# A change to a kernel

A Trainium2 kernel in raw Bass. Each change is traced through the code before it is run; then its result is given, and at the end why.

## The inputs

From the reference program:

~~~python
kernel_name = 'mk_adj_ffn_d1_adj_r2_d91a1e'
~~~

The reference program's inputs, by name, type and shape:

~~~text
x: float32 [1354, 512]
adj: float32 [1354, 1354]
L0_gnn_adj_scaling_factor: float32 []
L0_gnn_weight: float32 [512, 512]
L0_gnn_wgt_alpha: float32 []
L0_gnn_act_alpha: float32 []
L0_gnn_act_alpha2: float32 []
L0_ffn_Wr: float32 [512, 4]
L0_ffn_br: float32 [4]
L0_ffn_ln_g: float32 [4, 512]
L0_ffn_ln_b: float32 [4, 512]
L0_ffn_W_attn: float32 [4, 512, 1536]
L0_ffn_b_attn: float32 [4, 1536]
L0_ffn_W_proj: float32 [4, 512, 512]
L0_ffn_b_proj: float32 [4, 512]
~~~

## The kernel

This version passes the check below. Parts that the changes do not touch are left out, as marked.

~~~python
import concourse.bass as bass
from concourse import mybir
from contextlib import ExitStack
F32 = mybir.dt.float32
F16 = mybir.dt.float16
ALU = mybir.AluOpType
ACT = mybir.ActivationFunctionType
AXX = mybir.AxisListType.X
N, D, E, H = 1354, 512, 4, 16
HD = D // H
P = 128
T = -(-N // P)
TW = [min(P, N - P * t) for t in range(T)]
NP = T * P
QW = 512
NB = -(-N // QW)
BW = [min(QW, N - QW * c) for c in range(NB)]
BT = [list(range(4 * c, min(4 * c + 4, T))) for c in range(NB)]
C = D // P
KC = E * C
G = D // P
HG = P // HD
# ... lines 23 to 28 stand in the diff
LATE = 99512
EPS = 1e-5
MAGIC = 1.5 * 2.0 ** 23
XS = 2.0 ** -10
AS = 2.0 ** 6
MS = 2.0 ** 6
BIG = 2.0 ** 15
SCALE = HD ** -0.5
ROWS = [(c, r) for c in range(NB) for r in BT[0] + (BT[1] if c else []) + (BT[2] if c > 1 else [])]
NR = len(ROWS)
MAXP = [(t, p) for t in range(T) for p in range(t // 4 + 1)]
NM = len(MAXP)
NPC = NM + NB
VSTEPS = NB
# ... lines 43 to 47 left out
def pieces_of(k):
# ... lines 49 to 51 left out
    if k >= PRE:
        j, s = divmod(k - PRE, NR)
        if j < HG - 1:
            for p in range(NPC):
                at = p * 16 // NM if p < NM else 18 + p - NM
# ... lines 57 to 59 left out
def proj_by(k):
    total = NBLK * NMM
# ... lines 62 to 67 left out
    before = 12 * VSTEPS + 4 * (PRE - VSTEPS)
    s = min(k + 1 - PRE, SLOTS)
    return before + (total - before) * s // SLOTS
def blocks_of(k):
    return [n for n in range(NBLK) if proj_by(k - 1) < NMM * (n + 1) <= proj_by(k)]
def max_count(q):
# ... lines 74 to 83 stand in the diff
    ctx = ExitStack()
    with ctx:
        def sb(name, shape, dt):
            return ctx.enter_context(nc.sbuf_tensor(name, shape, dt))
        def sem(name):
            return ctx.enter_context(nc.semaphore(name))
        def carve(arena, at, shape, dt):
            size = 1
            for s in shape:
                size *= s
            nbytes = size * (4 if dt == F32 else 2)
            v = arena[:, at // 2:(at + nbytes) // 2]
            if dt == F32:
                v = v.bitcast(F32)
            if len(shape) == 2:
                v = v.rearrange("p (a b) -> p a b", b=shape[1])
            if len(shape) == 3:
                v = v.rearrange("p (a b c) -> p a b c", b=shape[1], c=shape[2])
            if len(shape) == 4:
                v = v.rearrange("p (a b c d) -> p a b c d", b=shape[1], c=shape[2], d=shape[3])
            return v, at + nbytes
        a_arena = sb("a_arena", [P, 2 * KC * N], F16)
        a_parts, _ = carve(a_arena, 0, [2, KC, N], F16)
        wstage = sb("wstage", [P, KC, P], F32)
        wq_part = sb("wq_part", [P, 2, KC, P], F16)
        ident32 = sb("ident32", [P, P], F32)
        ident16 = sb("ident16", [P, P], F16)
        neg_ident = sb("neg_ident", [P, P], F16)
        mask_k_over_q = sb("mask_k_over_q", [P, 2, P], F16)
        score = sb("score", [P, T, E], F32)
        score_rows = sb("score_rows", [96, N], F16)
        bias_rows = sb("bias_rows", [96, 3 * D], F16)
        bproj_rows = sb("bproj_rows", [96, D], F16)
        max_parts = sb("max_parts", [P, T, NB], F32)
        neg_max = sb("neg_max", [P, T], F32)
        neg_max16 = sb("neg_max16", [P, T], F16)
        s4 = sb("s4", [P, 4], F32)
        lnp = sb("lnp", [P, 2, KC], F32)
        br_sb = sb("br_sb", [P, E], F32)
        wr_sb = sb("wr_sb", [P, C, E], F32)
        stats = sb("stats", [P, 64], F32)
# ... lines 125 to 131 stand in the diff
        o += o % 4
        p_parts, o = carve(late, o, [4, 2, QW], F16)
        p_whole, o = carve(late, o, [2, QW], F32)
# ... lines 135 to 142 stand in the diff
        xm, o = carve(late, o, [2, D], F32)
        early = o
        x1t, o = carve(late, o, [2, D], F32)
        y_t, o = carve(late, o, [D], F32)
        xn_t, o = carve(late, o, [D], F32)
        xnT, o = carve(late, o, [2, C, QW], F32)
        assert o <= LATE, o
        xtmp, o = carve(late, early, [2, D], F32)
        stmp, o = carve(late, o, [2, D], F32)
        wraw, o = carve(late, o, [C * D], F32)
        wtmp, o = carve(late, o, [C * D], F32)
        assert o <= LATE, o
        ADJ_STAGE = 4
        adj_stage, o = carve(a_arena, 0, [ADJ_STAGE, N], F32)
        xqT, o = carve(a_arena, o, [2, C, N], F16)
        xq, o = carve(a_arena, o, [2, 2, D], F16)
        xe, o = carve(a_arena, o, [T, D], F32)
        wint, o = carve(a_arena, o, [C, D], F16)
        ones32, o = carve(a_arena, o, [P], F32)
        assert o <= 4 * KC * N, o
        wp_parts, o = carve(a_arena, 0, [2, KC, D], F16)
        ctxT, o = carve(a_arena, o, [2, 2, C, P], F16)
        x1_in, o = carve(a_arena, o, [2, D], F32)
# ... lines 166 to 173 stand in the diff
        x1_dram = nc.dram_tensor("x1_scratch", (N, D), F32, kind="Internal").ap()
        ps = ctx.enter_context(nc.psum_tensor("ps", [P, 8, QW], F32))
        def bank16(b):
            return ps[:, b, :].bitcast(F16)
        def w_part(i, part, kc):
            return wq_part[:, part, kc, :] if i == 0 else wkv_part[:, i - 1, part, kc, :]
# ... lines 180 to 204 left out
        gnn_done = sem("gnn_done")
        xm_loaded = [sem(f"xm_loaded{i}") for i in range(2)]
        x1_ready = sem("x1_ready")
        x1_stored = [sem(f"x1_stored{i}") for i in range(2)]
        xn_ready = sem("xn_ready")
        xn_transposed = sem("xn_transposed")
        xnT_ready = sem("xnT_ready")
        logits_done = sem("logits_done")
        logits_ready = sem("logits_ready")
        router_exp = sem("router_exp")
        score_ready = sem("score_ready")
        score_transposed = sem("score_transposed")
        score_rows_ready = sem("score_rows_ready")
# ... lines 218 to 225 stand in the diff
        proj_done = sem("proj_done")
        proj_hi = sem("proj_hi")
        proj_lo = sem("proj_lo")
        qk_loaded = [sem(f"qk_loaded{j}") for j in range(HG)]
# ... lines 230 to 260 left out
        def _(sp):
            for dst, src in ((s4[:, :], scal), (lnp[:, 0, :], lng), (lnp[:, 1, :], lnb),
                             (br_sb[:, :], br), (wr_sb[:, :, :], wr)):
                sp.dma_start(dst, src).then_inc(consts_loaded, 16)
            sp.dma_start(wraw, gw).then_inc(wraw_loaded, 16)
# ... lines 266 to 268 left out
            sp.dma_start(xe[:TW[-1], T - 1, :], x[P * (T - 1):N, :]).then_inc(xe_loaded[2], 16)
            for t in range(ADJ_STAGE):
                sp.dma_start(adj_stage[:TW[t], t, :], adjt[P * t:P * t + TW[t], :]).then_inc(adj_loaded[t], 16)
            for q in range(3):
                sp.dma_start(braw[32 * q:32 * q + E, 0:3 * D], ba).then_inc(biases_loaded, 16)
                sp.dma_start(braw[32 * q:32 * q + E, 3 * D:4 * D], bp).then_inc(biases_loaded, 16)
            for t in range(ADJ_STAGE, T):
                sp.wait_ge(adj_lo, t - ADJ_STAGE + 1)
                sp.dma_start(adj_stage[:TW[t], t % ADJ_STAGE, :], adjt[P * t:P * t + TW[t], :])\
                    .then_inc(adj_loaded[t % ADJ_STAGE], 16)
            for t in range(T):
                if t >= 2:
                    sp.wait_ge(x1_ready, t - 1)
                sp.dma_start(xm[:TW[t], t % 2, :], x[P * t:P * t + TW[t], :]).then_inc(xm_loaded[t % 2], 16)
                if t >= 1:
                    sp.wait_ge(x1_ready, t)
                    sp.dma_start(x1_dram[P * (t - 1):P * t, :], x1t[:, (t - 1) % 2, :])\
                        .then_inc(x1_stored[(t - 1) % 2], 16)
            sp.wait_ge(x1_ready, T)
            sp.dma_start(x1_dram[P * (T - 1):N, :], x1t[:TW[-1], (T - 1) % 2, :])\
                .then_inc(x1_stored[(T - 1) % 2], 16)
            def load_stack(j):
                for q, (part_q, part_k) in enumerate(((0, 0), (1, 0), (0, 1))):
# ... lines 292 to 297 stand in the diff
            with sp.Fori(0, G - 1) as g:
                sp.wait_ge(proj_lo, g * NBLK + 2 * NBLK)
                for j in range(HG):
# ... lines 301 to 308 stand in the diff
                sp.dma_start(x1_in[:TW[t], t % 2, :], x1_dram[P * t:P * t + TW[t], :]).then_inc(x1_loaded[t % 2], 16)
                if t >= 1:
                    sp.wait_ge(acc_ready, t)
                    sp.dma_start(out[P * (t - 1):P * t, :], acc[:, (t - 1) % 2, :])\
                        .then_inc(out_stored[(t - 1) % 2], 16)
            sp.wait_ge(acc_ready, T)
            sp.dma_start(out[P * (T - 1):N, :], acc[:TW[-1], (T - 1) % 2, :]).then_inc(out_stored[(T - 1) % 2], 16)
            for i in range(2):
                sp.wait_ge(out_stored[i], 16 * len(range(i, T, 2)))
        @block.gpsimd
        def _(pool):
# ... lines 320 to 346 left out
            def inverse_root(n, w, dst, src):
                pool.wait_ge(var_ready, n + 1)
                pool.tensor_tensor(dst, src, stats[:w, 11:12], ALU.pow).then_inc(rstd_ready, 1)
# ... lines 350 to 353 left out
            for t in range(T):
# ... lines 355 to 357 left out
                pool.tensor_tensor(xq[:TW[t], t % 2, 1], xe[:TW[t], t, :], xq[:TW[t], t % 2, 0],
                                   ALU.subtract).then_inc(xq_ready, 1)
                pool.wait_ge(adj_hi, t + 1)
                pool.tensor_tensor(adj_parts[:TW[t], 1, t, :], adj_stage[:TW[t], t % ADJ_STAGE, :],
                                   adj_parts[:TW[t], 0, t, :], ALU.subtract).then_inc(adj_lo, 1)
            def load_w(s):
                pool.dma_start(wstage[:, :, :], wa[s]).then_inc(w_loaded, 16)
            def split_w(i, s):
                pool.wait_ge(w_loaded, s * 16 + 16)
                dst = wq_part[:, :, :, :] if i == 0 else wkv_part[:, i - 1, :, :, :]
                pool.tensor_tensor(dst[:, 0], wstage[:, :, :], one[:, 0:1].unsqueeze(2).to_broadcast([P, KC, P]),
                                   ALU.mult).then_inc(w_hi, 1)
                pool.wait_ge(w_hi, s + 1)
                pool.tensor_tensor(dst[:, 1], wstage[:, :, :], dst[:, 0], ALU.subtract).then_inc(w_split, 1)
            pool.wait_ge(biases_split, 2)
            load_w(0)
            split_w(0, 0)
            for s in range(MID_STEPS):
                for m, q in ((s, 0), (s - 1, 1)):
# ... lines 377 to 402 stand in the diff
                pool.wait_ge(w_split if q == 0 else wp_split, 3 * G if q == 0 else q)
                pool.dma_start(wp_stage, wp[:, 4 * q:4 * q + 4, :]).then_inc(wp_loaded, 16)
                pool.wait_ge(wp_loaded, 16 * q + 16)
                pool.tensor_copy(wp_parts[:, 0, 4 * q:4 * q + 4, :], wp_stage).then_inc(wp_hi, 1)
                pool.wait_ge(wp_hi, q + 1)
                pool.tensor_tensor(wp_parts[:, 1, 4 * q:4 * q + 4, :], wp_stage,
                                   wp_parts[:, 0, 4 * q:4 * q + 4, :], ALU.subtract).then_inc(wp_split, 1)
        @block.scalar
        def _(act):
            act.wait_ge(gnn_scales, 1)
            for s in range(T + 3):
                if s < T:
# ... lines 415 to 418 left out
                    act.activation(xq[:w, s % 2, 0], xe[:w, s, :], ACT.Copy).then_inc(xq_hi, 1)
                    act.wait_ge(adj_scaled, s + 1)
                    act.activation(adj_parts[:w, 0, s, :], adj_stage[:w, s % ADJ_STAGE, :], ACT.Copy)\
                        .then_inc(adj_hi, 1)
                t = s - 1
                if 0 <= t < T:
                    act.wait_ge(xq_transposed, t + 1)
                    act.activation(xqT[:, :, :, P * t:P * t + TW[t]],
                                   bank16(t % 2).rearrange("p (h c n) -> p h c n", h=2, c=C)[:, :, :, :TW[t]],
                                   ACT.Copy).then_inc(xqT_ready, 1)
                t = s - 3
                if t >= 0:
                    act.wait_ge(sup_done, t + 1)
                    if t >= 2:
                        act.wait_ge(sup_read, t - 1)
                    act.activation(stmp[:TW[t], t % 2], ps[:TW[t], 2 + t % 2, :], ACT.Relu,
# ... lines 435 to 441 stand in the diff
                act.wait_ge(logits_ready, m + 1)
                act.activation(tile_stats[:TW[m], m % SR, 8:12], tile_stats[:TW[m], m % SR, 4:8], ACT.Exp,
                               bias=tile_stats[:TW[m], m % SR, 12:13],
                               accum_out=tile_stats[:TW[m], m % SR, 13:14]).then_inc(router_exp, 1)
            def rows(m):
# ... lines 447 to 491 stand in the diff
                        act.wait_ge(v_transposed, g * VSTEPS + k + 1)
                        src = bank16(6 + k % 2).rearrange("p (h t j d) -> p h t j d", h=2, t=4, j=HG)
                        full = [t for t in BT[k] if TW[t] == P]
                        ins = act.activation(v_tiles[:, full[0]:full[-1] + 1, :, 0:HD],
                                             src[:, 0, 0:len(full)], ACT.Copy)
                        if len(full) < len(BT[k]):
                            w = TW[-1]
                            ins = act.activation(v_tiles[:w, T - 1, :, 0:HD], src[:w, 0, len(full)], ACT.Copy)
                        ins.then_inc(v_hi, 1)
                    R = row_of(k)
                    if R is not None:
                        c, r = ROWS[R % NR]
                        q0, q1 = max(QW * c, P * r), QW * c + BW[c]
# ... lines 505 to 508 left out
                        act.activation(p_whole[:kw, R % 2, :q1 - q0], ps[:kw, 2 + R % 2, :q1 - q0], ACT.Exp,
                                       scale=SCALE).then_inc(exp_done, 1)
                    L = row_of(k - 1)
                    if L is not None:
                        c, r = ROWS[L % NR]
                        q0, q1 = max(QW * c, P * r), QW * c + BW[c]
# ... lines 515 to 518 left out
                        act.activation(p_parts[:kw, L % 4, 0, :q1 - q0], p_whole[:kw, L % 2, :q1 - q0],
                                       ACT.Copy).then_inc(p_hi, 1)
                    for q in pieces_of(k):
                        if q % NPC >= NM:
                            j, c = q // NPC, q % NPC - NM
                            act.wait_ge(piece_done, g * HG * NPC + q + 1)
                            act.activation(stack_q[96:97, j, QW * c:QW * c + BW[c]],
# ... lines 526 to 532 stand in the diff
                        n = len(BT[B % NB])
                        act.wait_ge(pv_row_done, g * SLOTS + L + 1)
                        if B >= 2:
                            act.wait_ge(ctx_written, g * HG * NB + B - 1)
                        whole = len([t for t in BT[B % NB] if TW[t] == P])
                        src = ps[:, 6 + B % 2, :n * VW].rearrange("p (t v) -> p t v", v=VW)
                        ins = act.activation(pv_copy[:, B % 2, :whole, :], src[:, :whole], ACT.Copy)
                        if whole < n:
                            ins = act.activation(pv_copy[:TW[-1], B % 2, whole, :], src[:TW[-1], whole], ACT.Copy)
# ... lines 542 to 545 left out
            for m in range(T):
                act.wait_ge(ctx_transposed, m + 1)
                if m >= 2:
                    act.wait_ge(out_done, E * (m - 1))
                act.activation(ctxT[:, m % 2, 0, :, :TW[m]],
                               ps[:, m % 2, :].rearrange("p (c n) -> p c n", c=C)[:, :, :TW[m]],
                               ACT.Copy).then_inc(ctxT_hi, 1)
        @block.vector
        def _(dve):
# ... lines 555 to 571 left out
            V.tensor_scalar(stats[:, 18:19], stats[:, 18:19], s4[:, 0:1], None, ALU.mult).then_inc(gnn_scales, 1)
# ... lines 573 to 593 left out
            V.tensor_tensor(stats[:, 8:9], stats[:, 6:7], stats[:, 6:7], ALU.mult).then_inc(wstat_in, 1)
            dve.wait_ge(wstat_out, 2)
            link(V.tensor_scalar(stats[:, 9:10], ps[:, 5, 0:1], 1.0 / P, stats[:, 5:6], ALU.mult, ALU.add))
            V.tensor_scalar(stats[:, 9:10], stats[:, 9:10], float(D * D) / (D * D - 1), None,
                            ALU.mult).then_inc(var_ready, 1)
# ... lines 599 to 602 left out
            V.tensor_scalar(wint.rearrange("p c n -> p (c n)"), wtmp, MAGIC, MAGIC, ALU.add,
                            ALU.subtract).then_inc(wint_ready, 1)
            dve.wait_ge(biases_loaded, 16 * 6)
            for rows_, at, n in ((bias_rows, 0, 3 * D), (bproj_rows, 3 * D, D)):
# ... lines 607 to 609 left out
                V.tensor_tensor(rows_[64:64 + E, 0:n], braw[64:64 + E, at:at + n], rows_[64:64 + E, 0:n],
                                ALU.subtract).then_inc(biases_split, 1)
# ... lines 612 to 619 left out
            def scale_adj(t):
                dve.wait_ge(adj_loaded[t % ADJ_STAGE], 16 * (t // ADJ_STAGE + 1))
                V.tensor_scalar(adj_stage[:TW[t], t % ADJ_STAGE, :], adj_stage[:TW[t], t % ADJ_STAGE, :],
                                stats[:TW[t], 20:21], None, ALU.mult).then_inc(adj_scaled, 1)
            def quantise_support(t):
# ... lines 625 to 631 left out
                V.tensor_scalar(sup_q[:w, t, :], stmp[:w, t % 2], MAGIC, None, ALU.subtract).then_inc(sup_read, 1)
# ... lines 633 to 642 left out
            def residual(m):
                w, st = TW[m], tile_stats[:TW[m], m % SR, :]
                dve.wait_ge(gnn_done, m + 1)
                dve.wait_ge(xm_loaded[m % 2], 16 * (m // 2 + 1))
                if m >= 2:
                    dve.wait_ge(x1_stored[m % 2], 16 * (m // 2))
                x1 = x1t[:w, m % 2, :]
                V.scalar_tensor_tensor(out=x1, in0=ps[:w, 2 + m % 2, :], scalar=stats[:w, 18:19],
                                       in1=xm[:w, m % 2, :], op0=ALU.mult, op1=ALU.add).then_inc(x1_ready, 1)
# ... lines 652 to 664 left out
            def layernorm_again(m):
# ... lines 666 to 669 left out
                V.tensor_scalar(xn_t[:w], y_t[:w], st[:, 20:21], st[:, 22:23], ALU.subtract,
                                ALU.mult).then_inc(xn_ready, 1)
# ... lines 672 to 674 left out
            def logits(m):
                w, st = TW[m], tile_stats[:TW[m], m % SR, :]
                dve.wait_ge(logits_done, m + 1)
                link(V.scalar_tensor_tensor(out=st[:, 4:8], in0=ps[:w, 5, 0:E], scalar=st[:, 23:24],
                                            in1=st[:, 0:4], op0=ALU.mult, op1=ALU.add))
                V.tensor_reduce(out=st[:, 12:13], in_=st[:, 4:8], axis=AXX, op=ALU.max,
                                negate=True).then_inc(logits_ready, 1)
            def router(m):
                w, st = TW[m], tile_stats[:TW[m], m % SR, :]
                dve.wait_ge(router_exp, m + 1)
                link(V.reciprocal(st[:, 19:20], st[:, 13:14]))
                link(V.tensor_scalar(score[:w, m, :], st[:, 8:12], st[:, 19:20], None, ALU.mult))
                if m >= 2:
                    dve.wait_ge(score_transposed, m - 1)
                V.tensor_copy(sc96[:w, m % 2, 64:64 + E], score[:w, m, :])
# ... lines 690 to 721 stand in the diff
                        dve.wait_ge(v_hi, g * VSTEPS + k + 1)
                        src = bank16(6 + k % 2).rearrange("p (h t j d) -> p h t j d", h=2, t=4, j=HG)
                        full = [t for t in BT[k] if TW[t] == P]
                        ins = V.tensor_copy(v_tiles[:, full[0]:full[-1] + 1, :, HD:2 * HD], src[:, 1, 0:len(full)])
                        if len(full) < len(BT[k]):
# ... lines 727 to 729 left out
                    for q in pieces_of(k):
                        j, p = divmod(q, NPC)
                        if p >= NM:
                            continue
                        t, b = MAXP[p]
                        kw = min(P * t + TW[t], QW * (b + 1)) - QW * b
                        dve.wait_ge(piece_done, g * HG * NPC + q + 1)
                        V.tensor_reduce(out=max_parts[:TW[t], t, b:b + 1], in_=ps[:TW[t], 4 + q % 2, :kw],
                                        axis=AXX, op=ALU.max).then_inc(max_read, 1)
                        if p == NM - 1:
                            dve.wait_ge(max_read, g * HG * NM + (j + 1) * NM)
                            dve.wait_ge(neg_max_ready, g * HG + j)
                            V.tensor_reduce(out=neg_max[:, :], in_=max_parts[:, :, :], axis=AXX, op=ALU.max,
                                            negate=True).then_inc(neg_max_made, 1)
                            dve.wait_ge(neg_max_made, g * HG + j + 1)
                            if j >= 1:
                                dve.wait_ge(max_row_written, g * HG * NB + NB * j)
                            w = TW[-1]
                            V.tensor_scalar(neg_max16[:, 0:T - 1], neg_max[:, 0:T - 1], 1.0 / MS, None, ALU.mult)
                            V.tensor_scalar(neg_max16[:w, T - 1:T], neg_max[:w, T - 1:T], 1.0 / MS, None,
                                            ALU.mult).then_inc(neg_max_ready, 1)
                    L = row_of(k - 1)
                    if L is not None:
                        c, r = ROWS[L % NR]
                        q0, q1 = max(QW * c, P * r), QW * c + BW[c]
                        kw = TW[r]
                        dve.wait_ge(p_hi, g * SLOTS + L + 1)
                        V.tensor_tensor(p_parts[:kw, L % 4, 1, :q1 - q0], p_whole[:kw, L % 2, :q1 - q0],
# ... lines 758 to 764 stand in the diff
                        j, c = divmod(B, NB)
                        n, t0 = len(BT[c]), BT[c][0]
                        whole = len([t for t in BT[c] if TW[t] == P])
                        parts = [(P, 0, whole)] + ([(TW[-1], whole, n)] if whole < n else [])
                        dve.wait_ge(pv_copied, g * HG * NB + B + 1)
                        dve.wait_ge(ctx_written, g * HG * NB + max(B - 1, 0))
# ... lines 771 to 777 left out
                        dve.wait_ge(pv_inv, g * HG * NB + B + 1)
                        dve.wait_ge(pv_sum, g * HG * NB + B + 1)
# ... lines 780 to 788 left out
            def split_ctx(m):
                dve.wait_ge(ctxT_hi, m + 1)
                V.tensor_tensor(ctxT[:, m % 2, 1, :, :TW[m]],
                                ps[:, m % 2, :].rearrange("p (c n) -> p c n", c=C)[:, :, :TW[m]],
                                ctxT[:, m % 2, 0, :, :TW[m]], ALU.subtract).then_inc(ctxT_lo, 1)
            split_ctx(0)
            n = 0
            for m in range(T):
# ... lines 797 to 799 left out
                dve.wait_ge(out_done, E * m + 1)
# ... lines 801 to 806 left out
                for e in range(E):
                    dve.wait_ge(acc_step, n)
                    dve.wait_ge(out_done, E * m + e + 1)
                    V.scalar_tensor_tensor(out=acc[:w, m % 2, :], in0=ps[:w, 2 + e, :],
                                           scalar=score[:w, m, e:e + 1], in1=acc[:w, m % 2, :],
                                           op0=ALU.mult, op1=ALU.add)\
                        .then_inc(acc_ready if e == E - 1 else acc_step, 1)
# ... lines 814 to 817 left out
        def _(pe):
            mm = nc.tensor.matmul
            pe.wait_ge(consts_made, N_CONSTS)
            pe.wait_ge(wstat_in, 1)
            mm(ps[:, 4, 0:2], ones32, stats[:, 2:4], start=True, stop=True).then_inc(wstat_out, 1)
            pe.wait_ge(wstat_in, 2)
            mm(ps[:, 5, 0:1], ones32, stats[:, 8:9], start=True, stop=True).then_inc(wstat_out, 1)
# ... lines 825 to 828 left out
            for s in range(T + 2):
                t = s
                if t < T:
# ... lines 832 to 835 left out
                    for part in range(2):
                        for c in range(C):
                            at = (part * C + c) * P
# ... lines 839 to 853 left out
            def aggregate(m):
# ... lines 855 to 867 left out
                ins.then_inc(gnn_done, 1)
            def transpose_xn(m):
                w = TW[m]
                pe.wait_ge(xn_ready, m + 1)
                if m >= 1:
                    pe.wait_ge(xnT_ready, m)
                for c in range(C):
                    ins = pe.transpose(ps[:, 4, P * c:P * c + w], xn_t[:w, P * c:P * c + P], ident32[:w, :w])
                ins.then_inc(xn_transposed, 1)
            def router_logits(m):
                w = TW[m]
                pe.wait_ge(xnT_ready, m + 1)
# ... lines 880 to 886 stand in the diff
                w = TW[m]
                pe.wait_ge(score_ready, m + 1)
                if m >= 1:
                    pe.wait_ge(score_rows_ready, m)
                pe.transpose(bank16(0)[0:96, 0:w], sc96[:w, m % 2, :], ident16[:w, :w])\
                    .then_inc(score_transposed, 1)
# ... lines 893 to 902 stand in the diff
                                 score[:w, m, e:e + 1].to_broadcast([w, P]), ident32[:w, :w],
# ... lines 904 to 912 stand in the diff
                    transpose_xn(s - 3)
                if 0 <= s - 4 < T:
# ... lines 915 to 944 stand in the diff
                        if k == 0:
                            pe.wait_ge(proj_lo, g * NBLK + NBLK)
                            pe.wait_ge(pv_copied, g * HG * NB)
                        if k == 2:
                            pe.wait_ge(v_hi, g * VSTEPS + 1)
                            pe.wait_ge(v_lo, g * VSTEPS + 1)
                        for part in range(2):
                            for t in BT[k]:
                                at = part * QW + P * (t % 4)
                                ins = pe.transpose(bank16(6 + k % 2)[:TW[t], at:at + P],
                                                   flat[:, part, 2, P * t:P * t + TW[t]], ident16[:, :])
                        ins.then_inc(v_transposed, 1)
                    R = row_of(k)
                    if R is not None:
# ... lines 959 to 963 left out
                        if R % NR == 0:
                            pe.wait_ge(max_row_written, g * HG * NB + NB * (j + 1))
# ... lines 966 to 974 left out
                    for q in pieces_of(k):
                        j, p = divmod(q, NPC)
                        if p == 0:
                            pe.wait_ge(qk_loaded[j], g * 96 + 96)
                        if q >= 2:
                            if (q - 2) % NPC < NM:
                                pe.wait_ge(max_read, g * HG * NM + max_count(q - 1))
                            else:
                                pe.wait_ge(max_row_written, g * HG * NB + row_count(q - 1))
                        if p < NM:
# ... lines 985 to 988 left out
                            ins = mm(ps[:w, 4 + q % 2, :kw], stack_q[0:96, j, P * t:P * t + w],
                                     stack_k[0:96, j, QW * b:QW * b + kw], start=True, stop=True)
                            if on_diagonal:
                                at = P * t - QW * b
                                ins = mm(ps[:w, 4 + q % 2, at:at + w], neg_ident[:w, :w],
                                         mask_k_over_q[:w, 0, :w], start=False, stop=True, skip_group_check=True)
                        else:
                            if p == NM:
                                pe.wait_ge(neg_max_ready, g * HG + j + 1)
                            for t in BT[p - NM]:
                                w = TW[t]
                                ins = mm(ps[0:1, 4 + q % 2, P * (t % 4):P * (t % 4) + w],
                                         neg_max16[:w, t:t + 1], ident16[:w, :w], start=True, stop=True)
# ... lines 1002 to 1008 stand in the diff
                        q0, kw = max(QW * c, P * r), TW[r]
                        B = j * NB + c
                        pe.wait_ge(p_lo, g * SLOTS + L + 1)
                        if L == 0:
                            pe.wait_ge(v_hi, g * VSTEPS + VSTEPS)
                            pe.wait_ge(v_lo, g * VSTEPS + VSTEPS)
                        if r == 0 and B >= 2:
                            pe.wait_ge(pv_copied, g * HG * NB + B - 1)
                        for t in BT[c]:
                            if t < r:
                                continue
                            for part in range(2):
                                ins = mm(ps[:TW[t], 6 + B % 2, VW * (t % 4):VW * (t % 4) + VW],
# ... lines 1022 to 1028 left out
            pe.wait_ge(ctx_written, G * HG * NB)
# ... lines 1030 to 1038 left out
            pe.wait_ge(wp_split, KC // 4)
# ... lines 1040 to 1090 left out
~~~

## The check

Each version is built for the chip and then run in the instruction-level simulator with its race detector on. The run must end, and the outputs must be finite and agree with the reference within bounds. A version can fail by a data race, a semaphore race, a deadlock, NaN or inf, wrong values, a read of memory that it has not written, or a refusal by the build. The simulator fills memory that was never written with NaN and refuses most reads of bytes that still belong to an earlier tile. The race detector takes semaphore waits and drains, with what follows from them, as order. Queue order serves between TensorE's matmuls and transposes, except in the row-tile case below; on another engine it does not order a compute instruction's write after an earlier compute instruction's read, whatever the distance. It also counts as data races, when nothing orders them, two engines on one PSUM bank and 32-partition quadrant, reads included; two matmuls from different row tiles of one tiling mode into one bank and quadrant; and two Pool instructions in which different Q7 cores both read or both write the same 16 partitions, the cores being counted from each operand's start partition. A wait on an engine's compute instruction covers its earlier compute instructions. Most reads of SBUF or PSUM bytes last written under another tensor's name are refused, padding included.

## Change 1, to the kernel above

~~~diff
--- before.py
+++ after.py
@@ -23,6 +23,7 @@
 VW = 2 * HD + 1
 NMM = 3 * KC + 1
 NBLK = 3 * NB
+RING = 4
 SR = 7
 N_CONSTS = 19
 X_LOADS = [(0, T // 2), (T // 2, T - 1)]
@@ -74,10 +75,10 @@
     return q // NPC * NM + min(q % NPC, NM)
 def row_count(q):
     return q // NPC * NB + max(q % NPC - NM, 0)
-MID_STEPS = T - 1 + 7 + 2
-def items_of(s):
-    return [(c, kc) for c in range(NB) for h in range(2) if s == BT[c][-1] + 7 + h
-            for kc in range(KC // 2 * h, KC // 2 * (h + 1))]
+MID_STEPS = T + 7
+HALVES_AT = {T: (0, 0), T + 1: (0, 1), T + 3: (1, 0)}
+TAIL = [("project", 0, 0), ("half", 1, 1), ("project", 0, 1), ("half", 2, 0), ("project", 0, 2), ("half", 2, 1)] \
+    + [("project", c, i) for c in (1, 2) for i in range(3)]
 def root_of(m, q):
     return 2 + (max(2 * m - 1, 0) if q == 0 else min(2 * m + 2, 2 * T - 1))
 def gnn_moe_attention(nc, x, adjt, scal, gw, wr, br, lng, lnb, wa, ba, wp, bp, out):
@@ -125,7 +126,10 @@
         tile_stats = sb("tile_stats", [P, SR, 24], F32)
         x_stats = sb("x_stats", [P, 2, T, 2], F32)
         late = sb("late", [P, LATE // 2], F16)
-        flat, o = carve(late, 0, [2, 3, N], F16)
+        ctx_t, o = carve(late, 0, [T, D], F32)
+        wkv_part, o = carve(late, o, [2, 2, KC, P], F16)
+        flat, o = carve(late, o, [2, 3, N], F16)
+        assert o <= 4 * T * N
         stack_q, o = carve(late, o, [HG, NP], F16)
         stack_k, o = carve(late, o, [HG, NP], F16)
         v_tiles, o = carve(late, o, [T, HG, VW], F16)
@@ -135,8 +139,6 @@
         pv_copy, o = carve(late, o, [2, 4, VW], F32)
         inv_sum, o = carve(late, o, [2, 4], F32)
         ctx_sum, o = carve(late, o, [2, 4, HD], F32)
-        ctx_t, o = carve(late, o, [T, D], F32)
-        wkv_part, o = carve(late, o, [2, 2, KC, P], F16)
         assert o <= LATE, o
         adj_parts, o = carve(late, 0, [2, T, N], F16)
         sup_q, o = carve(late, o, [T, D], F16)
@@ -166,8 +168,12 @@
         acc, o = carve(a_arena, o, [2, D], F32)
         wp_stage = wstage[:, :, :].rearrange("p a b -> p (a b)").rearrange("p (a b) -> p a b", b=D)
         braw = wstage[:, :, :].rearrange("p a b -> p (a b)")
-        u_t = braw[:, 0:2 * QW].rearrange("p (a b) -> p a b", b=QW)
-        as_t = braw[:, 2 * QW:4 * QW].rearrange("p (a b) -> p a b", b=QW)
+        u_t, o = carve(late, 0, [RING, QW], F32)
+        as_t, o = carve(late, o, [RING, QW], F32)
+        xnT_last, o = carve(late, o, [C, BW[2]], F32)
+        assert o <= 4 * T * D
+        def xnT_of(c):
+            return xnT_last if c == 2 else xnT[:, c]
         one = stats[:, 50:51]
         minus_half = sb("minus_half", [P, T], F32)
         sc96, _ = carve(a_arena, 4 * KC * N - 2 * 2 * 96, [2, 96], F16)
@@ -218,8 +224,10 @@
         score_spread = sem("score_spread")
         u_ready = sem("u_ready")
         as_ready = sem("as_ready")
-        a_hi = sem("a_hi")
-        a_lo = sem("a_lo")
+        a_hi_dve = sem("a_hi_dve")
+        a_hi_act = sem("a_hi_act")
+        a_lo_pool = sem("a_lo_pool")
+        a_lo_dve = sem("a_lo_dve")
         w_loaded = sem("w_loaded")
         w_hi = sem("w_hi")
         w_split = sem("w_split")
@@ -292,6 +300,8 @@
                     for stack, i, part in ((stack_q, 0, part_q), (stack_k, 1, part_k)):
                         sp.dma_start(stack[32 * q:32 * q + HD, j, 0:N],
                                      flat[HD * j:HD * j + HD, part, i, :]).then_inc(qk_loaded[j], 16)
+            for i in range(2):
+                sp.wait_ge(x1_stored[i], 16 * len(range(i, T, 2)))
             sp.wait_ge(proj_lo, NBLK)
             for j in range(HG):
                 load_stack(j)
@@ -301,8 +311,6 @@
                     sp.wait_ge(scores_done, g * SLOTS + (j + 1) * NR)
                     load_stack(j)
             sp.wait_ge(proj_done, G * NBLK)
-            for i in range(2):
-                sp.wait_ge(x1_stored[i], 16 * len(range(i, T, 2)))
             for t in range(T):
                 if t >= 2:
                     sp.wait_ge(acc_ready, t - 1)
@@ -377,26 +385,34 @@
                     if 0 <= m < T:
                         inverse_root(root_of(m, q), TW[m], tile_stats[:TW[m], m % SR, 22:23],
                                      tile_stats[:TW[m], m % SR, 21:22])
-                for c, kc in items_of(s):
+            def lo_parts(c, half):
+                for kc in range(half * KC // 2, (half + 1) * KC // 2, 2):
                     n = KC * c + kc
-                    pool.wait_ge(a_hi, n + 1)
-                    pool.tensor_tensor(a_parts[:, 1, kc, QW * c:QW * c + BW[c]], as_t[:, n % 2, :BW[c]],
-                                       a_parts[:, 0, kc, QW * c:QW * c + BW[c]], ALU.subtract).then_inc(a_lo, 1)
-            pool.wait_ge(a_lo, NB * KC)
+                    pool.wait_ge(a_hi_dve, n // 2 + 1)
+                    pool.tensor_tensor(a_parts[:, 1, kc, QW * c:QW * c + BW[c]], as_t[:, n % RING, :BW[c]],
+                                       a_parts[:, 0, kc, QW * c:QW * c + BW[c]], ALU.subtract).then_inc(a_lo_pool, 1)
+            pool.wait_ge(gnn_done, T)
+            for c in range(NB):
+                for half in range(2):
+                    lo_parts(c, half)
+                    if c == 0:
+                        i = half + 1
+                        pool.wait_ge(w_split, i)
+                        load_w(i)
+                        split_w(i, i)
             pool.wait_ge(x1_stored[0], 16 * len(range(0, T, 2)))
             pool.wait_ge(x1_stored[1], 16 * len(range(1, T, 2)))
-            for i in (1, 2):
-                pool.wait_ge(w_split, i)
-                load_w(i)
-                split_w(i, i)
-            pool.wait_ge(w_split, 3)
+            pool.wait_ge(logits_done, T)
+            pool.wait_ge(u_ready, KC * NB)
+            pool.wait_ge(a_lo_pool, KC // 2 * NB)
             step(pool.memset(stack_k[96:97, :, :], MS))
             step(pool.memset(v_tiles[:, :, :, 2 * HD:VW], 1.0))
+            pool.wait_ge(proj_done, NBLK - 2)
             with pool.Fori(0, G - 1) as g:
                 for i in range(3):
                     pool.wait_ge(w_split, g * 3 + 3 + i)
                     load_w(g * 3 + 3 + i)
-                    pool.wait_ge(proj_done, g * NBLK + NB * (i + 1))
+                    pool.wait_ge(proj_done, g * NBLK + (NB, NBLK - 1, NBLK)[i])
                     split_w(i, g * 3 + 3 + i)
             pool.wait_ge(proj_done, G * NBLK)
             for q in range(KC // 4):
@@ -435,7 +451,7 @@
                                    scale=stats[:TW[t], 17:18]).then_inc(sup_scaled, 1)
             def transposed(m):
                 act.wait_ge(xn_transposed, m + 1)
-                act.activation(xnT[:, m // 4 % 2, :, P * (m % 4):P * (m % 4) + TW[m]],
+                act.activation(xnT_of(m // 4)[:, :, P * (m % 4):P * (m % 4) + TW[m]],
                                ps[:, 4, :].rearrange("p (c n) -> p c n", c=C)[:, :, :TW[m]],
                                ACT.Copy).then_inc(xnT_ready, 1)
             def router(m):
@@ -447,45 +463,49 @@
                 act.wait_ge(score_transposed, m + 1)
                 act.activation(score_rows[:, P * m:P * m + TW[m]],
                                bank16(0)[0:96, 0:TW[m]], ACT.Copy).then_inc(score_rows_ready, 1)
-            def hi_of(n, c, kc):
-                act.wait_ge(xnT_ready, BT[c][-1] + 1)
-                act.wait_ge(as_ready, n + 1)
-                act.activation(a_parts[:, 0, kc, QW * c:QW * c + BW[c]], as_t[:, n % 2, :BW[c]],
-                               ACT.Copy).then_inc(a_hi, 1)
-            act.wait_ge(w_split, 1)
+            def expert_inputs(c, half):
+                def hi_part(kc):
+                    n = KC * c + kc
+                    act.wait_ge(as_ready, n + 1)
+                    act.activation(a_parts[:, 0, kc, QW * c:QW * c + BW[c]], as_t[:, n % RING, :BW[c]],
+                                   ACT.Copy).then_inc(a_hi_act, 1)
+                last = (half + 1) * KC // 2
+                for kc in range(half * KC // 2, last):
+                    n = KC * c + kc
+                    if n >= RING:
+                        act.wait_ge(as_ready, n - RING + 1)
+                    act.activation(u_t[:, n % RING, :BW[c]], xnT_of(c)[:, kc % C, :BW[c]], ACT.Identity,
+                                   scale=lnp[:, 0, kc:kc + 1], bias=lnp[:, 1, kc:kc + 1]).then_inc(u_ready, 1)
+                    if kc % 2 == 0 and kc > half * KC // 2:
+                        hi_part(kc - 1)
+                hi_part(last - 1)
+            def proj_evac(g, n, bank, first=False):
+                i, c = divmod(n, NB)
+                if i < 2 and not first:
+                    for j in range(HG):
+                        act.wait_ge(qk_loaded[j], g * 96)
+                act.activation(flat[:, 0, i, QW * c:QW * c + BW[c]], ps[:, bank, :BW[c]],
+                               ACT.Copy).then_inc(proj_hi, 1)
             for s in range(MID_STEPS):
-                items = items_of(s)
-                for c, kc in items:
-                    n = KC * c + kc
-                    if n >= 2:
-                        act.wait_ge(as_ready, n - 1)
-                    act.activation(u_t[:, n % 2, :BW[c]], xnT[:, c % 2, kc % C, :BW[c]], ACT.Identity,
-                                   scale=lnp[:, 0, kc:kc + 1], bias=lnp[:, 1, kc:kc + 1]).then_inc(u_ready, 1)
-                    if (c, kc) != items[0]:
-                        hi_of(n - 1, c, kc - 1)
-                if items:
-                    hi_of(KC * c + kc, c, kc)
                 if 0 <= s - 3 < T:
                     transposed(s - 3)
                 if 0 <= s - 5 < T:
                     router(s - 5)
                 if 0 <= s - 7 < T:
                     rows(s - 7)
-            def proj_evac(first, g, n):
-                i, c = divmod(n, NB)
-                act.wait_ge(proj_done, g * NBLK + n + 1)
-                if i < 2 and not first:
-                    for j in range(HG):
-                        act.wait_ge(qk_loaded[j], g * 96)
-                if n >= 2:
-                    act.wait_ge(proj_lo, g * NBLK + n - 1)
-                act.activation(flat[:, 0, i, QW * c:QW * c + BW[c]], ps[:, n % 2, :BW[c]],
-                               ACT.Copy).then_inc(proj_hi, 1)
+                if s in HALVES_AT:
+                    act.wait_ge(gnn_done, T)
+                    expert_inputs(*HALVES_AT[s])
+            b = 0
+            for what, c, q in TAIL:
+                if what == "half":
+                    expert_inputs(c, q)
+                else:
+                    act.wait_ge(proj_done, b + 1)
+                    proj_evac(0, NB * q + c, 2 + b % 2, first=True)
+                    b += 1
             act.wait_ge(x1_stored[0], 16 * len(range(0, T, 2)))
             act.wait_ge(x1_stored[1], 16 * len(range(1, T, 2)))
-            act.wait_ge(a_lo, NB * KC)
-            for n in range(NBLK):
-                proj_evac(True, 0, n)
             def group(g, with_proj):
                 for k in range(STEPS):
                     if k < VSTEPS:
@@ -526,7 +546,8 @@
                                            ps[0:1, 4 + q % 2, :BW[c]], ACT.Copy).then_inc(max_row_written, 1)
                     if with_proj:
                         for n in blocks_of(k):
-                            proj_evac(False, g + 1, n)
+                            act.wait_ge(proj_done, g * NBLK + NBLK + n + 1)
+                            proj_evac(g + 1, n, n % 2)
                     L = row_of(k - 3)
                     if L is not None and (L % NR == NR - 1 or ROWS[L % NR][0] != ROWS[L % NR + 1][0]):
                         B = L // NR * NB + ROWS[L % NR][0]
@@ -690,32 +711,56 @@
                 link(V.tensor_copy(sc96[:w, m % 2, 0:E], score[:w, m, :]))
                 V.tensor_tensor(sc96[:w, m % 2, 32:32 + E], score[:w, m, :], sc96[:w, m % 2, 0:E],
                                 ALU.subtract).then_inc(score_ready, 1)
+            def expert_inputs(c, half):
+                def lo_part(kc):
+                    n = KC * c + kc
+                    dve.wait_ge(a_hi_act, n // 2 + 1)
+                    V.tensor_tensor(a_parts[:, 1, kc, QW * c:QW * c + BW[c]], as_t[:, n % RING, :BW[c]],
+                                    a_parts[:, 0, kc, QW * c:QW * c + BW[c]], ALU.subtract).then_inc(a_lo_dve, 1)
+                last = (half + 1) * KC // 2
+                for kc in range(half * KC // 2, last):
+                    n = KC * c + kc
+                    dve.wait_ge(u_ready, n + 1)
+                    if kc % C == 0:
+                        dve.wait_ge(score_spread, E * c + kc // C + 1)
+                    if n >= RING:
+                        dve.wait_ge(a_lo_dve if n % 2 else a_lo_pool, (n - RING) // 2 + 1)
+                    V.tensor_tensor(as_t[:, n % RING, :BW[c]], u_t[:, n % RING, :BW[c]],
+                                    ps[:, 6 + kc // C % 2, :BW[c]], ALU.mult).then_inc(as_ready, 1)
+                    if kc % 2 == 0:
+                        if kc > half * KC // 2:
+                            lo_part(kc - 1)
+                        dve.wait_ge(as_ready, n + 1)
+                        V.tensor_copy(a_parts[:, 0, kc, QW * c:QW * c + BW[c]], as_t[:, n % RING, :BW[c]])\
+                            .then_inc(a_hi_dve, 1)
+                lo_part(last - 1)
+            def proj_evac(g, n, bank):
+                i, c = divmod(n, NB)
+                V.tensor_tensor(flat[:, 1, i, QW * c:QW * c + BW[c]], ps[:, bank, :BW[c]],
+                                flat[:, 0, i, QW * c:QW * c + BW[c]], ALU.subtract).then_inc(proj_lo, 1)
             for s in range(MID_STEPS):
+                if 0 <= s - 5 < T:
+                    logits(s - 5)
+                if 0 <= s - 6 < T:
+                    router(s - 6)
                 if s < T:
                     residual(s)
                 if 0 <= s - 2 < T:
                     layernorm_again(s - 2)
                 if 0 <= s - 1 < T:
                     layernorm(s - 1)
-                if 0 <= s - 5 < T:
-                    logits(s - 5)
-                if 0 <= s - 6 < T:
-                    router(s - 6)
-                for c, kc in items_of(s):
-                    n = KC * c + kc
-                    dve.wait_ge(u_ready, n + 1)
-                    dve.wait_ge(score_spread, E * c + kc // C + 1)
-                    if n >= 2:
-                        dve.wait_ge(a_lo, n - 1)
-                    V.tensor_tensor(as_t[:, n % 2, :BW[c]], u_t[:, n % 2, :BW[c]],
-                                    ps[:, 6 + kc // C % 2, :BW[c]], ALU.mult).then_inc(as_ready, 1)
-            def proj_evac(g, n):
-                i, c = divmod(n, NB)
-                dve.wait_ge(proj_hi, g * NBLK + n + 1)
-                V.tensor_tensor(flat[:, 1, i, QW * c:QW * c + BW[c]], ps[:, n % 2, :BW[c]],
-                                flat[:, 0, i, QW * c:QW * c + BW[c]], ALU.subtract).then_inc(proj_lo, 1)
-            for n in range(NBLK):
-                proj_evac(0, n)
+                if s in HALVES_AT:
+                    expert_inputs(*HALVES_AT[s])
+            b = 0
+            for what, c, q in TAIL:
+                if what == "half":
+                    expert_inputs(c, q)
+                else:
+                    dve.wait_ge(proj_hi, b + 1)
+                    proj_evac(0, NB * q + c, 2 + b % 2)
+                    b += 1
+            dve.wait_ge(x1_stored[0], 16 * len(range(0, T, 2)))
+            dve.wait_ge(x1_stored[1], 16 * len(range(1, T, 2)))
             def group(g, with_proj):
                 for k in range(STEPS):
                     if k < VSTEPS:
@@ -758,7 +803,8 @@
                                         p_parts[:kw, L % 4, 0, :q1 - q0], ALU.subtract).then_inc(p_lo, 1)
                     if with_proj:
                         for n in blocks_of(k):
-                            proj_evac(g + 1, n)
+                            dve.wait_ge(proj_hi, g * NBLK + NBLK + n + 1)
+                            proj_evac(g + 1, n, n % 2)
                     L = row_of(k - 4)
                     if L is not None and (L % NR == NR - 1 or ROWS[L % NR][0] != ROWS[L % NR + 1][0]):
                         B = L // NR * NB + ROWS[L % NR][0]
@@ -880,7 +926,7 @@
                 if m >= 1:
                     pe.wait_ge(logits_ready, m)
                 for c in range(C):
-                    ins = mm(ps[:w, 5, 0:E], xnT[:, m // 4 % 2, c, P * (m % 4):P * (m % 4) + w], wr_sb[:, c, :],
+                    ins = mm(ps[:w, 5, 0:E], xnT_of(m // 4)[:, c, P * (m % 4):P * (m % 4) + w], wr_sb[:, c, :],
                              start=(c == 0), stop=(c == C - 1))
                 ins.then_inc(logits_done, 1)
             def transpose_score(m):
@@ -893,10 +939,8 @@
             def spread_scores(c, half):
                 pe.wait_ge(score_ready, BT[c][-1] + 1)
                 for e in (2 * half, 2 * half + 1):
-                    if half:
-                        pe.wait_ge(as_ready, KC * c + C * (e - 1))
-                    elif c:
-                        pe.wait_ge(as_ready, KC * c)
+                    if E * c + e >= 2:
+                        pe.wait_ge(as_ready, C * (E * c + e - 1))
                     for m in BT[c]:
                         w = TW[m]
                         ins = mm(ps[:, 6 + e % 2, P * (m % 4):P * (m % 4) + w],
@@ -904,9 +948,6 @@
                                  start=True, stop=True)
                     ins.then_inc(score_spread, 1)
             for s in range(MID_STEPS):
-                for c in range(NB):
-                    if 0 <= s - BT[c][-1] - 7 < 2:
-                        spread_scores(c, s - BT[c][-1] - 7)
                 if s < T:
                     aggregate(s)
                 if 0 <= s - 3 < T:
@@ -915,30 +956,34 @@
                     router_logits(s - 4)
                 if 0 <= s - 7 < T:
                     transpose_score(s - 7)
-            def project(g, q):
-                n, mi = divmod(q, NMM)
+                if s in HALVES_AT:
+                    spread_scores(*HALVES_AT[s])
+            def project(n, mi, bank, bias_at):
                 i, c = divmod(n, NB)
-                dst = ps[:, n % 2, :BW[c]]
-                if mi == 0:
-                    if c == 0:
-                        pe.wait_ge(w_split, g * 3 + i + 1)
-                    if n >= 2:
-                        pe.wait_ge(proj_lo, g * NBLK + n - 1)
+                dst = ps[:, bank, :BW[c]]
                 if mi < 3 * KC:
                     kc, (part_w, part_a) = mi // 3, ((0, 0), (0, 1), (1, 0))[mi % 3]
-                    mm(dst, w_part(i, part_w, kc), a_parts[:, part_a, kc, QW * c:QW * c + BW[c]],
-                       start=(mi == 0), stop=False)
-                else:
-                    at = i * P if isinstance(g, int) and g == 0 else g * 3 * P + i * P
-                    mm(dst, bias_rows[0:96, bass.ds(at, P)], score_rows[0:96, QW * c:QW * c + BW[c]],
-                       start=False, stop=True).then_inc(proj_done, 1)
+                    return mm(dst, w_part(i, part_w, kc), a_parts[:, part_a, kc, QW * c:QW * c + BW[c]],
+                              start=(mi == 0), stop=False)
+                return mm(dst, bias_rows[0:96, bass.ds(bias_at, P)], score_rows[0:96, QW * c:QW * c + BW[c]],
+                          start=False, stop=True).then_inc(proj_done, 1)
             pe.wait_ge(biases_split, 2)
-            pe.wait_ge(score_rows_ready, T)
-            for n in range(NBLK):
-                if n < NB:
-                    pe.wait_ge(a_lo, KC * (n + 1))
-                for q in range(NMM * n, NMM * n + NMM):
-                    project(0, q)
+            b = 0
+            for what, c, q in TAIL:
+                if what == "half":
+                    spread_scores(c, q)
+                    continue
+                if c == 0:
+                    pe.wait_ge(w_split, q + 1)
+                if q == 0:
+                    pe.wait_ge(a_lo_pool, KC // 2 * (c + 1))
+                    pe.wait_ge(a_lo_dve, KC // 2 * (c + 1))
+                    pe.wait_ge(score_rows_ready, BT[c][-1] + 1)
+                if b >= 2:
+                    pe.wait_ge(proj_lo, b - 1)
+                for mi in range(NMM):
+                    project(NB * q + c, mi, 2 + b % 2, q * P)
+                b += 1
             def group(g, with_proj):
                 for k in range(STEPS):
                     if k < VSTEPS:
@@ -1002,7 +1047,12 @@
                         ins.then_inc(piece_done, 1)
                     if with_proj:
                         for q in range(proj_by(k - 1), proj_by(k)):
-                            project(g + 1, q)
+                            n, mi = divmod(q, NMM)
+                            if mi == 0 and n % NB == 0:
+                                pe.wait_ge(w_split, g * 3 + 3 + n // NB + 1)
+                            if mi == 0 and n >= 2:
+                                pe.wait_ge(proj_lo, g * NBLK + NBLK + n - 1)
+                            project(n, mi, n % 2, g * 3 * P + 3 * P + n // NB * P)
                     L = row_of(k - 2)
                     if L is not None:
                         j, (c, r) = L // NR, ROWS[L % NR]
~~~

### Trace

1. The diff in order.
 - Constants: RING=4, MID_STEPS=T+7, HALVES_AT, TAIL.
 - `late`: ctx_t and wkv_part move to the front, then flat.
 - u_t, as_t and new xnT_last leave wstage/xnT for `late` offset 0.
 - Semaphores: a_hi and a_lo become four, one per engine.
 - SP: x1_stored waits move before the first load_stack.
 - Pool: lo parts for even kc, weight splits interleaved, new waits before the memsets, and new proj_done values.
 - ACT and DVE: expert_inputs halves, odd/even hi and lo, DVE mid-loop reordered, proj_evac with bank argument.
 - PE: xnT_of, spread_scores waits, project signature, TAIL order on banks 2/3.

2. Sizes. N=1354, T=11, last tile 74, BW=512,512,330, KC=16, NBLK=9.
 - ctx_t is 22528 B, wkv_part ends at 38912, flat (16248) ends at 55160, under 4*T*N=59576.
 - stack_q ends at 66424, stack_k at 77688, v_tiles at 83408, p_parts at 91600, p_whole at 95696. The later pieces only lose moved tensors, so LATE holds.
 - u_t 8192 + as_t 8192 + xnT_last 4*330*4=5280 gives 21664, under 22528.
 - The last xnT_last slice is columns 256..330, which fits exactly.

3. Does xnT_last overwrite adj_parts while PE reads it? ACT reaches `transposed(8)` at s=11, before its `gnn_done` wait. It waits xn_transposed 9, which PE raises at s=11 after aggregate(10) at s=10. That wait covers the earlier matmuls. u_t follows `act.wait_ge(gnn_done, T)`, as_t follows u_ready, wkv_part follows Pool's gnn_done wait. Closed.

4. Removed `act.wait_ge(xnT_ready, ...)`: does ACT read its own xnT unordered? Half (0,0) is at s=11. ACT router(3) at s=8 waited logits_ready 4, and PE router_logits(3) had waited xnT_ready 4. For (1,0) at s=14, router(9) waited logits_ready 10. For c=2, router(10) at s=15 gives xnT_ready 11 through the same chain. Closed.

5. Ring, first trips.
 - n=0: u, as, DVE copy hi, Pool lo.
 - n=1: ACT hi issued at kc=2, DVE lo at kc=2 after `a_hi_act` 1.
 - n=4 rewrites as_t slot 0 after a_lo_pool 1, and Pool had waited a_hi_dve 1, so the DVE copy's read is covered.
 - n=5 waits a_lo_dve 1, and lo(1) was already issued.
 - n=9 waits a_lo_dve 3, and lo(5) was issued at kc=6.
 - Last: n=46 waits a_lo_pool 22, n=47 waits a_lo_dve 22 (n=43).
 - u slot: ACT waits as_ready n-3. This matches the DVE read of n-4.

6. Deadlock at the first half? DVE at n=4 needs Pool's lo of n=0, but Pool first finishes all inverse roots. The last is root 23 (m=10, q=1), paired with layernorm(10), which DVE issues at s=11 before the half. The emission of var_ready there is in left-out lines; the root numbering 2s+1, 2s+2 (s from 1 to 10) fits residual(s), layernorm(s-1). Other needs at s=11: PE router_logits(7) waits logits_ready 7, and DVE's logits(6) now comes before its half. ACT rows(4) needs transpose_score(4), whose score_ready 5 came at s=10. At s=12 PE spread e=2 waits as_ready 4, e=3 waits 8, both from half (0,0). No cycle.

7. DVE reordering. logits(s-5) needs PE step s-1, router(s-6) needs ACT step s-1. Those need DVE no later than step s-1. The tile_stats slot of residual(s) is s%7, router(s-7) ran a step earlier. It is sound.

8. spread_scores. Index j=E*c+e reuses the bank of j-2, released at as_ready 4(j-1). For (1,0): 12 and 16, both reached by n=15. DVE waits score_spread at each kc%4==0. Banks 6 and 7 are never written while read.

9. TAIL is walked in one order by PE, ACT and DVE: P00,H11,P01,H20,P02,H21, then c=1, c=2.
 - P00 waits w_split 1, both a_lo at 8, score_rows_ready 4.
 - P01 and P02 wait w_split 2 and 3. Pool supplies these after lo_parts(0,0) and (0,1), without needing a projection.
 - Block b≥2 waits proj_lo b-1, so bank 2+b%2 is evacuated by ACT and DVE.
 - Banks 2/3 after residual(10): transpose_xn(10) waited xn_ready 11, behind that read.

10. Are weights replaced too early? The c-major order uses wq at b=0,3,6, wk last at 7, wv last at 8. Pool waits proj_done 7 (NBLK-2), then 8 and 9. For g≥1 the n order is i-major, and 3, 8, 9 suffice. PE's group waits (g+1)*3+i+1 match split counts. The bias offset g*3P+3P+iP equals the former offset at g+1.

11. proj_evac lost ACT's proj_lo wait. Within a group each n writes its own flat slice. Against the former group, PE waited proj_lo g*9+9 at k=0 before any new proj_done; qk_loaded still guards the DMA reads. For group 0, banks 0/1 were last used by transpose_score and earlier; score_rows_ready 11 was waited at c=2. Closed.

12. Memsets. v_tiles (77688..83408) lies on x1t, y_t, xn_t and the first 280 B of xnT. Waits: x1_stored both, logits_done 11 (covers PE transposes and DVE's layernorms), u_ready 48 (ACT reads). The removed w_split 3 wait: split_w(2) precedes Pool's lo for c=1, and a_lo_pool 24 covers it, so the partition-96 memset is ordered after other cores' writes. PE sees the memsets through w_split 4, raised later on Pool.

13. ctx_t over as_t: Pool's last as_t read is a_lo_pool 24. PE waits 24 before P(2,0), then proj_done, proj_hi, DVE. ACT's v_tiles and p_whole writes over its own xnT reads come after proj_done 9, behind a_lo for every n. stack_k over x1t: SP waits x1_stored first, DVE likewise for v_tiles.

14. sc96 is the last 384 B of a_arena, that is a_parts part 1, kc 15, columns 1162 on. Only DVE lo of n=47 touches it, in H21. Its score_spread follows transpose_score(10) on PE. a_parts over xqT, wint and ones32 comes after gnn_done 11. Fine.

15. Forecast: no fault met. The riskiest access is xnT_last written at s=11 over adj_parts without a direct gnn_done wait; `act.wait_ge(xn_transposed, m + 1)` closes it through PE queue order. What remains uncertain is the left-out layernorm and `step` lines.

Verdict before the run: it passes the check (chance of passing: 84 in 100).

### Result

The version passed the check.

## Why change 1 passed

A near version failed with a data race:

~~~text
RaceCondition: Single-core race (core 0)
WRITE(wq_part) without proper synchronization with prior op READ(wq_part) which is PE instruction #716, but this WRITE is only synchronized with PE instructions through #714.
Prior Instruction I-6092 :  PE Matmult out=[dt.float32@ps_set+1536:[[4096, 128], [1, 512]]] in=[dt.float16@a_arena_set+22176:[[43328, 128], [1, 512]], dt.float16@wq_part_set:[[4096, 128], [1, 128]]] start_tensor_calc=False stop_tensor_calc=False tile_size=(128, 128) tile_position=(0, 0) 
[cut]
~~~

From that version to this one:

~~~diff
--- before.py
+++ after.py
@@ -408,9 +408,10 @@
             step(pool.memset(stack_k[96:97, :, :], MS))
             step(pool.memset(v_tiles[:, :, :, 2 * HD:VW], 1.0))
+            pool.wait_ge(proj_done, NBLK - 2)
             with pool.Fori(0, G - 1) as g:
                 for i in range(3):
                     pool.wait_ge(w_split, g * 3 + 3 + i)
                     load_w(g * 3 + 3 + i)
-                    pool.wait_ge(proj_done, g * NBLK + NB * (i + 1))
+                    pool.wait_ge(proj_done, g * NBLK + (NB, NBLK - 1, NBLK)[i])
                     split_w(i, g * 3 + 3 + i)
             pool.wait_ge(proj_done, G * NBLK)
~~~

The easiest place to break is the reuse of the weight buffers. `TAIL` now projects chunk by chunk, so `wq_part` is read by blocks b=0, 3 and 6, the key weights last by b=7 and the value weights last by b=8. Pool's first loop trip overwrites all three.

The near version waited for `NB * (i + 1)`: 3, 6, 9. At 3, blocks 3 and 6 had still to read `wq_part`. Its message shows this. Output offset 1536 is bank 3, the bank of b=3. The moving offset 22176 is 16·1354+512, which is part 1, kc 0, chunk 1: the second matmul of b=3. Pool's write was ordered only through #714, the last `spread_scores` matmul of H21, just before b=3, and the read is #716.

`pool.wait_ge(proj_done, NBLK - 2)` raises the first wait to 7, after b=6. The tuple `(NB, NBLK - 1, NBLK)[i]` gives 8 and 9 for the others; the old 6 would have left b=7 open (not run separately). Later groups run projection-major, so g·9+3, g·9+8 and g·9+9 suffice.

The deciding rule, from the check's text, is that a wait on an engine's compute instruction covers that instruction and its earlier compute instructions, so the count must reach the last reader.

On a chip. No chip run of this version is shown, and a pass in the simulator leaves that open.

The trace in hindsight. The forecast was right. Step 10 decided it: it lists the last users of each weight buffer and matches them to 7, 8 and 9, which is the fault the near version had. Step 15 ranked `xnT_last` over `adj_parts` as the riskiest access instead; the run supports its closing line as well.

The byte sums of steps 2, 12 and 14 and the ring counts of step 5 recount to the same values.

Step 6 rested partly on left-out layernorm lines for the pairing of inverse roots, and step 12 on the left-out `step`; the pass settles both in the simulator.

To carry over. When blocks are reordered from projection-major to chunk-major, recount for each weight buffer which block reads it last, and check that the wait before its overwrite reaches that block's count, on the first loop trip as well as on later ones.
